# A change to a kernel

A Trainium2 kernel in raw Bass for eight cores. Each change is traced through the code before it is run; then its result is given, and at the end why.

## The inputs

From the reference program:

~~~python
kernel_name = 'mk_seq_preln_d1_jaxref_1024_4ea94b'
def setup_inputs(seed: int = 0):
    np.random.seed(seed)
    _w = jnp.asarray
    def _L0_attn_setup():
        import jax, jax.numpy as jnp
        import numpy as np
        B, T, D = (2, 2048, 1024)
        H = 16
        HD = D // H
        DL = 512
        NR = 64
        EPS = 1.1920929e-07
        def _rms_norm(x, w):
            ms = jnp.mean(jnp.square(x), axis=-1, keepdims=True)
            return x * jax.lax.rsqrt(ms + EPS) * w
        key = jax.random.key(seed)
        ks = jax.random.split(key, 10)
        s = 0.02
        return {'x': jax.random.normal(ks[0], (B, T, D), dtype=jnp.float32), 'W_DQ': jax.random.normal(ks[1], (DL, HD), dtype=jnp.float32) * s, 'W_UQ': jax.random.normal(ks[2], (HD, DL), dtype=jnp.float32) * s, 'W_DKV': jax.random.normal(ks[3], (2 * DL, HD), dtype=jnp.float32) * s, 'W_UKV': jax.random.normal(ks[4], (2 * HD, 2 * DL), dtype=jnp.float32) * s, 'W_QR': jax.random.normal(ks[5], (NR, HD), dtype=jnp.float32) * s, 'W_KR': jax.random.normal(ks[6], (NR, HD), dtype=jnp.float32) * s, 'W_O': jax.random.normal(ks[7], (HD, HD), dtype=jnp.float32) * s, 'q_norm_w': jnp.ones((HD,), dtype=jnp.float32), 'k_norm_w': jnp.ones((HD,), dtype=jnp.float32)}
    _L0_attn_in = _L0_attn_setup()
    def _L0_ffn_setup():
        import jax, jax.numpy as jnp
        import numpy as np
        N_EMBD = 1024
        N_STATE = 4096
        key = jax.random.key(seed)
        k_x, k_w1, k_b1, k_w2, k_b2 = jax.random.split(key, 5)
        x = jax.random.normal(k_x, (4, 2048, N_EMBD), dtype=jnp.float32)
        w1 = jax.random.normal(k_w1, (N_EMBD, N_STATE), dtype=jnp.float32) * (1.0 / np.sqrt(N_EMBD))
        b1 = jax.random.normal(k_b1, (N_STATE,), dtype=jnp.float32) * 0.02
        w2 = jax.random.normal(k_w2, (N_STATE, N_EMBD), dtype=jnp.float32) * (1.0 / np.sqrt(N_STATE))
        b2 = jax.random.normal(k_b2, (N_EMBD,), dtype=jnp.float32) * 0.02
        return {'x': x, 'w1': w1, 'b1': b1, 'w2': w2, 'b2': b2}
    _L0_ffn_in = _L0_ffn_setup()
    _d = {
        "L0_attn_x": _L0_attn_in["x"],
        "L0_attn_W_DQ": _L0_attn_in["W_DQ"],
        "L0_attn_W_UQ": _L0_attn_in["W_UQ"],
        "L0_attn_W_DKV": _L0_attn_in["W_DKV"],
        "L0_attn_W_UKV": _L0_attn_in["W_UKV"],
        "L0_attn_W_QR": _L0_attn_in["W_QR"],
        "L0_attn_W_KR": _L0_attn_in["W_KR"],
        "L0_attn_W_O": _L0_attn_in["W_O"],
        "L0_attn_q_norm_w": _L0_attn_in["q_norm_w"],
        "L0_attn_k_norm_w": _L0_attn_in["k_norm_w"],
        "L0_ffn_w1": _L0_ffn_in["w1"],
        "L0_ffn_b1": _L0_ffn_in["b1"],
        "L0_ffn_w2": _L0_ffn_in["w2"],
        "L0_ffn_b2": _L0_ffn_in["b2"],
    }
    _x0 = _d["L0_attn_x"]
    _d["L0_attn_x"] = jax.random.normal(jax.random.fold_in(jax.random.key(seed), 1), (32, 2048, 1024), dtype=_x0.dtype)
    del _x0
    return _d
~~~

## The kernel

This version passes the check below. Parts that the changes do not touch are left out, as marked.

~~~python
import numpy as np
import concourse.bass as bass
import concourse.mybir as mybir
from concourse.bass_utils import run_bass_kernel_spmd
from contextlib import ExitStack
F32 = mybir.dt.float32
BF16 = mybir.dt.bfloat16
AF = mybir.ActivationFunctionType
ALU = mybir.AluOpType
AX = mybir.AxisListType
B, T, D = 4, 2048, 1024
FF = 4096
H = 16
HD = 64
DL = 512
NFC = D // 128
NHC = FF // 128
NB = T // 512
NW = B * NB
NT = NW * 4
NPAIR = H // 2
# ... lines 22 to 76 stand in the diff
                    evict = None
                    continue
                yield "second", first - 1, q
                q += 1
# ... lines 81 to 102 stand in the diff
    for kind, a, k in schedule():
        if kind == "context" and k == 4 * qb_of(a) + 3:
            done.append(a)
        if kind == "slot":
            ends[a] = done
            done = []
    return ends
# ... lines 110 to 128 stand in the diff
    wdq_d = nc.dram_tensor("WDQ", [DL, HD], F32, kind="ExternalInput").ap()
    wuq_d = nc.dram_tensor("WUQ", [HD, DL], F32, kind="ExternalInput").ap()
    wdkv_d = nc.dram_tensor("WDKV", [2 * DL, HD], F32, kind="ExternalInput").ap()
# ... lines 132 to 137 left out
    w1_d = nc.dram_tensor("W1", [D, FF], F32, kind="ExternalInput").ap()
    b1_d = nc.dram_tensor("B1", [FF], F32, kind="ExternalInput").ap()
    w2_d = nc.dram_tensor("W2", [FF, D], F32, kind="ExternalInput").ap()
    b2_d = nc.dram_tensor("B2", [D], F32, kind="ExternalInput").ap()
    y_out = nc.dram_tensor("y", [B, T, D], F32, kind="ExternalOutput").ap()
    x2s = nc.dram_tensor("x2s", [B * T, D], F32, kind="Internal").ap()
    k_s = nc.dram_tensor("k_s", [B, NPAIR, 128, T], BF16, kind="Internal").ap()
    v_s = nc.dram_tensor("v_s", [B, NPAIR, 128, 16, 128], BF16, kind="Internal").ap()
    w1_s = nc.dram_tensor("w1_s", [8, 128, NFC, 512], BF16, kind="Internal").ap()
    w2_s = nc.dram_tensor("w2_s", [8, 128, 16, 256], BF16, kind="Internal").ap()
    es = ExitStack()
    with es:
# ... lines 150 to 164 left out
        b1col = sb("b1col", [128, NHC])
        bias_w = sb("bias_w", [128, 128], BF16)
        b2r = sb("b2r", [128, D], BF16)
        ps_s = ps("ps_s", [128, 1024])
        ps_t = ps("ps_t", [128, 1024])
# ... lines 170 to 172 left out
        def sem(name):
            return nc.alloc_semaphore(name)
        def sems(name, k):
            return [nc.alloc_semaphore(f"{name}{i}") for i in range(k)]
        d_w = sem("d_w")
        po_chain = sem("po_chain")
# ... lines 179 to 185 stand in the diff
        ac_lnv = sem("ac_lnv")
        ac_rstd = sem("ac_rstd")
        po_xh = sem("po_xh")
        d_xt = sems("d_xt", 2)
        d_x2l = sems("d_x2l", 2)
        dv_bs2 = sem("dv_bs2")
        dv_bn2 = sem("dv_bn2")
        ac_lnv2 = sem("ac_lnv2")
        ac_rstd2 = sem("ac_rstd2")
        po_x2h = sem("po_x2h")
        d_x2t = sems("d_x2t", 2)
        dv_ms = sem("dv_ms")
        ac_lnr = sem("ac_lnr")
        ac_rs = sem("ac_rs")
        po_xk = sem("po_xk")
        d_xq = sems("d_xq", 2)
        d_xk = sems("d_xk", 2)
        d_vs = sems("d_vs", 2)
        ac_vt = sem("ac_vt")
        ac_k3 = sem("ac_k3")
        d_ks = sems("d_ks", 2)
        d_kl = sems("d_kl", 3)
        d_vl = sems("d_vl", 2)
        pe_s = sem("pe_s")
        dv_s = sem("dv_s")
        dv_m8 = sem("dv_m8")
        dv_hi = sem("dv_hi")
# ... lines 213 to 218 stand in the diff
        ac_rl = sem("ac_rl")
        dv_cx = sem("dv_cx")
        d_cx = sems("d_cx", 2)
        d_xp = sems("d_xp", 3)
# ... lines 223 to 228 stand in the diff
        dv_y = sem("dv_y")
        d_xr = sems("d_xr", 4)
        d_o = sems("d_o", 4)
        with ExitStack() as su:
# ... lines 233 to 250 left out
            b1_raw = tb("b1_raw", [NHC, 128])
            b2_raw = tb("b2_raw", [128, D])
            b2_hi = tb("b2_hi", [128, D], BF16)
# ... lines 254 to 256 left out
            wv_t = tb("wv_t", [HD, HD])
            t1_t = tb("t1_t", [HD, HD])
        hT = sb("hT", [128, NHC * 512], BF16)
# ... lines 260 to 266 stand in the diff
            rstd = [asb(f"rstd{i}", [128, 1], F32) for i in range(2)]
            xl2 = [asb(f"xl2{i}", [128, D], F32) for i in range(2)]
            x2h = [asb(f"x2h{i}", [128, D]) for i in range(2)]
            bst2 = [asb(f"bst2{i}", [128, 12], F32) for i in range(2)]
            mv2 = [asb(f"mv2{i}", [128, 2], F32) for i in range(2)]
            lnv2 = [asb(f"lnv2{i}", [128, 1], F32) for i in range(2)]
            rstd2 = [asb(f"rstd2{i}", [128, 1], F32) for i in range(2)]
            x2T = asb("x2T", [128, NFC * 512])
            wst = [asb(f"wst{i}", [128, 4096]) for i in range(RING)]
            xr = [asb(f"xr{i}", [128, D], F32) for i in range(4)]
            k_sb = [asb(f"k_sb{i}", [128, T]) for i in range(3)]
            v_sb = [asb(f"v_sb{i}", [128, T]) for i in range(2)]
            p_t = [asb(f"p_t{i}", [128, 1024]) for i in range(4)]
            qT = [asb(f"qT{i}", [128, NFC * 512]) for i in range(2)]
            xT = asb("xT", [128, NFC * 512])
            xkT = asb("xkT", [128, NFC * 512])
            xln = [asb(f"xln{i}", [128, D], F32) for i in range(2)]
            xq = asb("xq", [128, D])
            xk = asb("xk", [128, D])
# ... lines 286 to 294 stand in the diff
            cxT = [asb(f"cxT{i}", [128, 512]) for i in range(2)]
            mcol = [asb(f"mcol{i}", [128, 32], F32) for i in range(2)]
            m8 = asb("m8", [128, 8], F32)
            mst = [asb(f"mst{i}", [128, 512]) for i in range(2)]
            mrow = [asb(f"mrow{i}", [128, 512]) for i in range(2)]
        def consumed(c):
            w, j = divmod(c, 16)
            return (pe_h, 32 * w + 4 * j + 4) if j < 8 else (pe_y, 8 * w + j - 7)
        POSET = 21
        def pool_program(g):
            g.memset(id_f[:], 0.0).then_inc(po_chain, 1)
            g.memset(tri_q[:], 0.0).then_inc(po_chain, 1)
            g.memset(tri_k[:], 0.0).then_inc(po_chain, 1)
            g.memset(aux_w[:], 0.0).then_inc(po_chain, 1)
            g.wait_ge(po_chain, 4)
            g.affine_select(out=id_f[:], in_=id_f[:], compare_op=ALU.not_equal,
                            fill=1.0, base=0, pattern=[[-1, 128]],
                            channel_multiplier=1).then_inc(po_set, 1)
            g.affine_select(out=tri_q[:], in_=tri_q[:], compare_op=ALU.is_ge,
                            fill=NEG_BIG, base=0, pattern=[[-1, 128]],
                            channel_multiplier=1).then_inc(po_set, 1)
            g.affine_select(out=tri_k[:], in_=tri_k[:], compare_op=ALU.is_ge,
                            fill=NEG_BIG, base=0, pattern=[[1, 128]],
# ... lines 318 to 340 left out
            def load_x(n):
                w, tc = divmod(n, 4)
                b, qb = divmod(w, NB)
                t0 = qb * 512 + tc * 128
                g.dma_start(out=xln[n % 2][:], in_=x_in[b, t0:t0 + 128, :]
                            ).then_inc(d_x[n % 2], 16)
            def load_k(n):
                w, p = divmod(n, NPAIR)
                b, qb = divmod(w, NB)
                i = p // 2
                g.wait_ge(d_ks[i % 2], 16 * (2 * w + i // 2 + 1))
                if n >= 3:
                    g.wait_ge(ac_ex, units_before(4 * (n - 2)))
                g.dma_start(out=k_sb[n % 3][:, 0:512 * (qb + 1)],
                            in_=k_s[b, p, :, 0:512 * (qb + 1)]).then_inc(d_kl[n % 3], 16)
            def load_v(n):
                w, p = divmod(n, NPAIR)
                b, qb = divmod(w, NB)
                g.wait_ge(d_vs[0], 16 * (2 * w + 2))
                g.wait_ge(d_vs[1], 16 * (2 * w + 2))
                if n >= 2:
                    g.wait_ge(pe_pv, units_before(4 * (n - 1)))
                g.dma_start(out=v_sb[n % 2][:, 0:512 * (qb + 1)
                                            ].rearrange("p (t f) -> p t f", f=128),
                            in_=v_s[b, p, :, 0:4 * (qb + 1), :]
                            ).then_inc(d_vl[n % 2], 16)
            def load_xp(n):
                w, p = divmod(n, NPAIR)
                b, qb = divmod(w, NB)
                if n >= 3:
                    g.wait_ge(d_x2[n % 3], 16 * (n // 3))
                g.dma_start(out=xp[n % 3][:].rearrange("p (c f) -> p c f", f=128),
                            in_=x_in[b, qb * 512:(qb + 1) * 512, p * 128:(p + 1) * 128
                                     ].rearrange("(c k) f -> k c f", k=128)
                            ).then_inc(d_xp[n % 3], 16)
            def residual(n):
                w, p = divmod(n, NPAIR)
                g.wait_ge(d_cx[n % 2], 16 * (n // 2 + 1))
                g.wait_ge(d_xp[n % 3], 16 * (n // 3 + 1))
                g.tensor_tensor(out=xp[n % 3][:], in0=xp[n % 3][:], in1=cxT[n % 2][:],
                                op=ALU.add).then_inc(po_res, 1)
                g.wait_ge(po_res, n + 1)
                g.dma_start(out=x2s[w * 512:(w + 1) * 512, p * 128:(p + 1) * 128
                                    ].rearrange("(c k) f -> k c f", k=128),
                            in_=xp[n % 3][:].rearrange("p (c f) -> p c f", f=128)
                            ).then_inc(d_x2[n % 3], 16)
# ... lines 387 to 396 stand in the diff
                g.wait_ge(d_x2l[j % 2], 16 * (j // 2 + 1))
                g.wait_ge(ac_rstd2, j + 1)
                if j >= 2:
                    g.wait_ge(d_x2t[j % 2], 16 * (j // 2))
# ... lines 401 to 413 stand in the diff
                    load_k(n + 1)
                if 0 <= n < NP and qt == 3:
                    load_v(n)
                for nt in tile_at(gs, 1):
                    normalise(nt)
                    if nt + 2 < NT:
                        g.wait_ge(po_xh, nt + 1)
# ... lines 421 to 433 stand in the diff
                    g.tensor_tensor(out=xk[:].rearrange("p (h f) -> p h f", f=HD), in0=xh_h,
                                    in1=rs_h[:, :, 1:2].to_broadcast([128, H, HD]),
# ... lines 436 to 455 stand in the diff
            sy.dma_start(out=wdq_t[:].rearrange("p (c f) -> p c f", f=HD),
                         in_=wdq_d.rearrange("(c p) f -> p c f", p=128)).then_inc(d_w, 16)
            sy.dma_start(out=wuq_t[:], in_=wuq_d).then_inc(d_w, 16)
# ... lines 459 to 471 left out
                sy.dma_start(out=b2_raw[32 * r:32 * r + 1, :],
                             in_=b2_d.rearrange("(o f) -> o f", o=1)).then_inc(d_w, 16)
            def tile_of(dst, tc):
# ... lines 475 to 492 stand in the diff
                sy.dma_start(out=xr[qr][:].rearrange("p (c f) -> p c f", f=256),
                             in_=x2s[w * 512:(w + 1) * 512, qr * 256:(qr + 1) * 256
                                     ].rearrange("(c p) f -> p c f", p=128)
                             ).then_inc(d_xr[qr], 16)
            def store(w, qr):
                b, qb = divmod(w, NB)
                sy.wait_ge(dv_y, 4 * w + qr + 1)
                sy.dma_start(out=y_out[b, qb * 512:(qb + 1) * 512, qr * 256:(qr + 1) * 256
                                       ].rearrange("(c p) f -> p c f", p=128),
# ... lines 502 to 507 stand in the diff
                    load_weights(16 * gs + 8 + k // 8 - 1 + RING)
                if kind == "evict":
                    store(gs, k)
                if kind == "first" and k >= 28:
                    fetch(gs, k - 28)
                if kind != "slot":
# ... lines 514 to 522 stand in the diff
                    if m >= 2:
                        sy.wait_ge(ac_ex, units_before(4 * (m - 1)))
                    sy.dma_start_transpose(
                        out=mrow[m % 2][:].rearrange("p (c q) -> p c q", q=128),
                        in_=mst[m % 2][:]).then_inc(d_mr[m % 2], 16)
                for m in CTX_IN.get(gs - 1, ()):
# ... lines 529 to 534 left out
                for nt in tile_at(gs, 2):
                    wn, tc = divmod(nt, 4)
                    if wn > 0:
                        sy.wait_ge(ac_k3, 4 * wn)
                    x_transpose(nt, tile_of(xT, tc))
                for wf, tc in ffn_tile_at(gs, 0):
# ... lines 541 to 549 left out
                for wf, tc in ffn_tile_at(gs, 4):
                    j = wf * 4 + tc
                    sy.wait_ge(po_x2h, j + 1)
                    if wf > 0 and tc == 0:
# ... lines 554 to 567 stand in the diff
                        sy.wait_ge(ac_ex, units_before(32 * (wn - 1)))
                    sy.dma_start_transpose(out=tile_of(qT[wn % 2], tc), in_=xq[:]
                                           ).then_inc(d_xq[nt % 2], 16)
                    if wn > 0:
                        sy.wait_ge(ac_k3, 4 * wn)
                    sy.dma_start_transpose(out=tile_of(xkT, tc), in_=xk[:]
                                           ).then_inc(d_xk[nt % 2], 16)
                for wn, p in keys_at(gs):
                    b, qb = divmod(wn, NB)
                    i = p // 2
                    sy.wait_ge(ac_k3, 4 * wn + i + 1)
                    sy.dma_start(out=k_s[b, p:p + 2, :, qb * 512:(qb + 1) * 512
# ... lines 580 to 582 left out
        def pe_program(t):
            su_a, su_b = ps_t, ps_f
# ... lines 585 to 593 left out
            t.transpose(su_a[:, 384:384 + NHC], b1_raw[:], id_f[0:NHC, 0:NHC]
# ... lines 595 to 620 left out
                     ).then_inc(pe_su, 1)
            t.wait_ge(dv_su, 4)
            t.matmul(su_b[0:HD, 512:576], wkr_t[:], t1_t[:], start=True, stop=True
# ... lines 624 to 629 stand in the diff
                return ps_t
            def score_unit(gs, ci):
                n, qt = divmod(gs, 4)
                w, p = divmod(n, NPAIR)
                qb = w % NB
                u = units_before(gs) + ci
                wd = min(512, 128 * (4 * qb + qt + 1) - ci * 512)
                if qt == 0 and ci == 0:
                    t.wait_ge(d_kl[n % 3], 16 * (n // 3 + 1))
                    if p == 0:
                        for i in range(2):
# ... lines 641 to 646 stand in the diff
                                 qT[w % 2][r0:r0 + HD, p * 512 + qt * 128:p * 512 + (qt + 1) * 128],
                                 k_sb[n % 3][r0:r0 + HD, ci * 512:ci * 512 + wd],
                                 start=True, stop=ci < qb)
                if ci == qb:
                    for hi in range(2):
                        r0 = hi * HD
                        t.matmul(ps_s[:, hi * 512 + wd - 128:hi * 512 + wd], idlo[r0:r0 + HD, :],
                                 neg_q[r0:r0 + HD, :], start=False, stop=False)
                    for hi in range(2):
                        r0 = hi * HD
                        i = t.matmul(ps_s[:, hi * 512 + wd - 64:hi * 512 + wd],
# ... lines 658 to 660 left out
            def key_block(m, kb):
                w, p = divmod(m, NPAIR)
                qb = w % NB
                q0 = max(0, kb - 4 * qb) * 128
                bank = ring_bank()
                if kb == 0:
                    t.wait_ge(d_mr[m % 2], 16 * (m // 2 + 1))
                for hi in range(2):
                    r0 = hi * HD
                    t.matmul(bank[:, hi * 512 + q0:(hi + 1) * 512], aux_w[r0:r0 + HD, :],
                             mrow[m % 2][r0:r0 + HD, q0:512], start=True, stop=False)
                for hi in range(2):
                    r0 = hi * HD
                    i = t.matmul(bank[:, hi * 512 + q0:(hi + 1) * 512],
                                 k_sb[m % 3][r0:r0 + HD, kb * 128:(kb + 1) * 128],
                                 qT[w % 2][r0:r0 + HD, p * 512 + q0:(p + 1) * 512],
                                 start=False, stop=kb < 4 * qb)
                if kb >= 4 * qb:
                    for hi in range(2):
                        r0 = hi * HD
                        c0 = hi * 512 + q0
                        t.matmul(bank[:, c0:c0 + HD], idlo[r0:r0 + HD, :],
                                 neg_k[r0:r0 + HD, HD:128], start=False, stop=False)
                    for hi in range(2):
                        r0 = hi * HD
                        c0 = hi * 512 + q0
                        i = t.matmul(bank[:, c0:c0 + 128], idhi[r0:r0 + HD, :],
                                     neg_k[r0:r0 + HD, :], start=False, stop=True)
                i.then_inc(pe_t, 1)
            def context(m, kb):
                qb = qb_of(m)
                last = 4 * qb + 3
                q0 = max(0, kb - 4 * qb) * 128
                tb_n = units_before(4 * m) + kb
# ... lines 695 to 699 left out
                for hi in range(2):
                    t.matmul(ps_pv[hi * HD:(hi + 1) * HD, q0:512],
                             v_sb[m % 2][:, kb * 128 + hi * HD:kb * 128 + (hi + 1) * HD],
                             p_t[tb_n % 4][:, hi * 512 + q0:(hi + 1) * 512],
                             start=(kb == 0), stop=(kb == last))
                for hi in range(2):
                    i = t.matmul(ps_l[hi * HD:(hi + 1) * HD, q0:512], ones_w[:],
                                 p_t[tb_n % 4][:, hi * 512 + q0:(hi + 1) * 512],
                                 start=(kb == 0), stop=(kb == last))
# ... lines 709 to 725 stand in the diff
                    for i in range(2):
                        t.wait_ge(d_xk[i], 16 * (2 * wn + 2))
                for j in range(2):
                    c0 = (p0 + j) * 512
                    t.matmul(bank[:, j * 512:(j + 1) * 512], a_bd[:], xkT[:, c0:c0 + 512],
                             start=True, stop=False)
                    i = t.matmul(bank[:, j * 512:(j + 1) * 512], b_bd[:], xT[:, c0:c0 + 512],
                                 start=False, stop=True)
                i.then_inc(pe_t, 1)
            def first_layer(w, hc):
                k = w * NHC + hc
                c = 16 * w + hc // 4
                bank = (ps_f, ps_t)[hc % 4 // 2][:, hc % 2 * 512:(hc % 2 + 1) * 512]
                if hc == 0:
                    for i in range(2):
                        t.wait_ge(d_x2t[i], 16 * (2 * w + 2))
                    if w > 0:
                        t.wait_ge(dv_y, 4 * w)
                if hc % 4 == 0:
                    t.wait_ge(d_ws[c % RING], 16 * (c // RING + 1))
                if hc == 2:
                    ring_bank()
                if hc >= 4:
                    t.wait_ge(ac_h, k - 3)
                wv = wst[c % RING][:].rearrange("p (c h) -> p c h", h=512)
                for fc in range(NFC):
                    i = t.matmul(bank, wv[:, fc, hc % 4 * 128:(hc % 4 + 1) * 128],
# ... lines 753 to 755 left out
            def second_layer(w, q):
                qr, part = divmod(q, 16)
                c = 16 * w + 8 + q // 8
                if q == 0:
                    t.wait_ge(ac_h, (w + 1) * NHC)
                if q % 8 == 0:
                    t.wait_ge(d_ws[c % RING], 16 * (c // RING + 1))
                if part == 0:
                    if qr > 0:
                        t.wait_ge(dv_y, 4 * w + qr)
                    for j in range(2):
                        r0 = j * HD
                        t.matmul(ps_f[:, j * 512:(j + 1) * 512], bias_w[r0:r0 + HD, :],
                                 b2r[r0:r0 + HD, qr * 256:(qr + 1) * 256
# ... lines 770 to 772 left out
                for kc in (2 * part, 2 * part + 1):
                    for tc in range(4):
                        i = t.matmul(ps_f[:, tc * 256:(tc + 1) * 256],
                                     hT[:, kc * 512 + tc * 128:kc * 512 + (tc + 1) * 128],
                                     wst[c % RING][:, kc % 16 * 256:(kc % 16 + 1) * 256],
                                     start=False, stop=(kc == NHC - 1 and tc % 2 == 1))
                if part % 8 == 7:
                    i.then_inc(pe_y, 1)
# ... lines 781 to 786 stand in the diff
                elif kind == "context":
                    context(a, k)
                elif kind == "first":
                    first_layer(a, k)
                    taken = ac_h, a * NHC + k + 1
# ... lines 792 to 801 stand in the diff
        def dve_program(v):
            su_a, su_b = ps_t, ps_f
            v.wait_ge(pe_su, 1)
# ... lines 805 to 807 left out
            v.tensor_copy(b1col[:], su_a[:, 384:384 + NHC]).then_inc(dv_su, 1)
# ... lines 809 to 848 left out
            def ln_stats(n, x):
                if n >= 2:
                    v.wait_ge(dv_bn, n - 1)
                for half in range(2):
                    i = v.bn_stats(out=bst[n % 2][:, half * 6:half * 6 + 6],
                                   in_=x[:, half * 512:(half + 1) * 512])
# ... lines 855 to 858 left out
                v.bn_aggr(out=mv[n % 2][:], in_=bst[n % 2][:]).then_inc(dv_bn, 1)
            def ln_stats2(j):
# ... lines 861 to 863 left out
                for half in range(2):
                    i = v.bn_stats(out=bst2[j % 2][:, half * 6:half * 6 + 6],
                                   in_=xl2[j % 2][:, half * 512:(half + 1) * 512])
# ... lines 867 to 871 left out
            def row_max(m):
                nu = qb_of(m) + 1
                v.wait_ge(dv_s, units_before(4 * m + 4))
                if m > 0:
                    v.wait_ge(dv_lo, m)
                v.tensor_reduce(out=m8[:],
                                in_=mcol[m % 2][:].rearrange("p (s c) -> p s c", c=4)[:, :, 0:nu],
                                axis=AX.X, op=ALU.max).then_inc(dv_m8, 1)
# ... lines 880 to 895 left out
            for kind, a, k in schedule():
                if kind == "score":
                    n, qt = divmod(a, 4)
                    u = units_before(a) + k
                    wd = min(512, 128 * (4 * qb_of(n) + qt + 1) - k * 512)
# ... lines 901 to 903 left out
                    v.tensor_reduce(
                        out=mcol[n % 2][:].rearrange("p (s c) -> p s c", c=4
                                                     )[:, 2 * qt:2 * qt + 2, k],
                        in_=ps_s[:].rearrange("p (h c) -> p h c", c=512)[:, :, 0:wd],
                        axis=AX.X, op=ALU.max).then_inc(dv_s, 1)
                    if qt == 0 and k == 0 and n >= 1:
                        split_max(n - 1)
                    if summed is not None:
                        divide(summed)
                        summed = None
                elif kind == "context":
                    if k == 0 and summed is not None:
                        divide(summed)
                        summed = None
                    if k == 4 * qb_of(a) + 3:
                        summed = a
                elif kind == "slot":
                    if summed is not None:
                        divide(summed)
                        summed = None
                    if 0 <= a < NSLOT and a % 4 == 3:
                        row_max(a // 4)
                    if a == NSLOT:
                        split_max(NP - 1)
                    for nt in tile_at(a, 0):
                        v.wait_ge(d_x[nt % 2], 16 * (nt // 2 + 1))
# ... lines 930 to 941 stand in the diff
                    for j in range(2):
                        i = v.tensor_tensor(out=xr[k][:, j * 512:(j + 1) * 512],
                                            in0=ps_f[:, j * 512:(j + 1) * 512],
                                            in1=xr[k][:, j * 512:(j + 1) * 512], op=ALU.add)
                    i.then_inc(dv_y, 1)
        def act_program(a):
            def ln_rstd(n):
# ... lines 949 to 953 left out
                a.activation(out=lnv[n % 2][:], in_=mv[n % 2][:, 1:2], func=AF.Ln, bias=c_lneps[:]
# ... lines 955 to 967 left out
            def exp_block(m, kb, unit):
                q0 = max(0, kb - 4 * qb_of(m)) * 128
                tb_n = units_before(4 * m) + kb
                a.wait_ge(pe_t, unit + 1)
                if tb_n >= 4:
                    a.wait_ge(pe_pv, tb_n - 3)
                a.activation(
# ... lines 975 to 988 stand in the diff
                    in_=src[:, :, :, 0:128], func=AF.Square)
                a.activation(
# ... lines 991 to 1003 stand in the diff
                a.wait_ge(pe_t, unit + 1)
                if i >= 2:
                    a.wait_ge(d_ks[i % 2], 16 * (i // 2))
                a.activation(out=kst[i % 2][:], in_=ps_t[:], func=AF.Copy
                             ).then_inc(ac_k3, 1)
            def inverse_sum(m):
                a.wait_ge(pe_pv, units_before(4 * m + 4))
# ... lines 1011 to 1015 left out
            ring = 0
            for kind, b, k in schedule():
                if kind == "block":
                    exp_block(b, k, ring)
                    ring += 1
                elif kind == "context" and k == 4 * qb_of(b) + 3:
                    inverse_sum(b)
                elif kind == "slot":
                    for nt in tile_at(b, 1):
# ... lines 1025 to 1039 stand in the diff
                    a.wait_ge(pe_h, b * NHC + k + 1)
                    if k == 0 and b > 0:
                        a.wait_ge(pe_y, 8 * b)
                    a.activation(out=hT[:, k * 512:(k + 1) * 512], in_=bank[:, c0:c0 + 512],
# ... lines 1044 to 1056 left out
def kernel(L0_attn_x, L0_attn_W_DQ, L0_attn_W_UQ, L0_attn_W_DKV, L0_attn_W_UKV,
# ... lines 1058 to 1075 left out
    return np.concatenate([r["y"] for r in res.results], axis=0)
~~~

## The check

Each version is built for the chip and then run in the instruction-level simulator with its race detector on. The run must end, and the outputs must be finite and agree with the reference within bounds. A version can fail by a data race, a semaphore race, a deadlock, NaN or inf, wrong values, a read of memory that it has not written, or a refusal by the build. The simulator fills memory that was never written with NaN and refuses most reads of bytes that still belong to an earlier tile.

## Change 1, to the kernel above

~~~diff
--- before.py
+++ after.py
@@ -22,55 +22,53 @@
 NP = NW * NPAIR
 NSLOT = NP * 4
 LAG = 6
-END = NSLOT + 26
+BURST = 20
+END = NSLOT + BURST + 1
 LN_EPS = 1e-5
 RMS_EPS = 1.1920929e-07
 NEG_BIG = -1e30
 RING = 3
-EVERY = 80
-FILL = 0.87
 def qb_of(n):
     return (n // NPAIR) % NB
 def units_before(g):
     w, s = divmod(g, 32)
     b, qb = divmod(w, NB)
     return 32 * (b * 10 + qb * (qb + 1) // 2) + s * (qb + 1)
-def first_slot(k):
-    x = EVERY * (k + 1) + 28
-    b, r = divmod(x, 10 * 32)
-    qb = max(q for q in range(NB) if 16 * q * (q + 1) <= r)
-    g = 32 * (NB * b + qb) + (r - 16 * qb * (qb + 1)) // (qb + 1)
-    return max(g, 32 * (k + 1) + 22)
+def steps_in(gs):
+    ns = qb_of(gs // 4) + 1 if 0 <= gs < NSLOT else 0
+    m = (gs - LAG) // 4
+    nk = qb_of(m) + 1 if 0 <= m < NP else 0
+    return ns, nk, max(ns, nk, 1)
 def schedule():
     late = []
     first = 0
     q = 64
     evict = None
-    credit = 0.0
+    credit = fill = 0.0
     for gs in range(-32, END):
-        ns = qb_of(gs // 4) + 1 if 0 <= gs < NSLOT else 0
+        ns, nk, steps = steps_in(gs)
         m, part = divmod(gs - LAG, 4)
-        nk = qb_of(m) + 1 if 0 <= m < NP else 0
-        for i in range(max(ns, nk, 1)):
+        for i in range(steps):
             if i < ns:
                 yield "score", gs, i
             if i < nk:
                 yield "block", m, part * nk + i
                 late.append((m, part * nk + i))
-            if len(late) > 1 or (late and nk == 0):
+            while late and (nk == 0 or len(late) > (2 if late[0][1] == 0 else 1)):
                 yield ("context",) + late.pop(0)
-            credit = min(credit + FILL, 1.9)
+            credit = min(credit + fill, 3)
             if evict is not None:
                 yield ("evict",) + evict
                 evict = None
-            elif q < 64 and credit >= 1:
+            while evict is None and q < 64 and credit >= 1:
                 yield "second", first - 1, q
                 credit -= 1
                 q += 1
                 if q % 16 == 0:
                     evict = first - 1, q // 16 - 1
         yield "slot", gs, 0
-        if first < NW - 1 and gs == first_slot(first):
+        w, s = divmod(gs, 32)
+        if s == BURST:
             while q < 64 or evict is not None:
                 if evict is not None:
                     yield ("evict",) + evict
@@ -81,22 +79,19 @@
                 if q % 16 == 0:
                     evict = first - 1, q // 16 - 1
             for hc in range(NHC):
-                yield "first", first, hc
-            first += 1
-            q = 0
-    if evict is not None:
-        yield ("evict",) + evict
-    while q < 64:
+                if w > 0:
+                    yield "first", first, hc
+                if hc % 2 == 1 and w + 1 < NW:
+                    yield "project", (w + 1) * 4 + hc // 8, hc // 2 % 4
+            if w > 0:
+                first += 1
+                q = 0
+                credit = 0.0
+                fill = 68 / sum(steps_in(g)[2] for g in range(gs + 1, gs + 33))
+    for q in range(64):
         yield "second", first - 1, q
-        q += 1
-        if q % 16 == 0:
-            yield "evict", first - 1, q // 16 - 1
-    for hc in range(NHC):
-        yield "first", first, hc
-    for q in range(64):
-        yield "second", first, q
         if q % 16 == 15:
-            yield "evict", first, q // 16
+            yield "evict", first - 1, q // 16
 def context_slots():
     ends = {}
     done = []
@@ -110,19 +105,22 @@
 CTX_IN = context_slots()
 def tile_at(g, k):
     w, s = divmod(g, 32)
-    tc, r = divmod(s - k, 5)
+    tc, r = divmod(s - k, 4)
     if r == 0 and 0 <= tc < 4 and w + 1 < NW:
         yield (w + 1) * 4 + tc
+def scaled_at(g, k):
+    w, s = divmod(g, 32)
+    if 0 <= s - BURST - 1 - k < 4 and w + 1 < NW:
+        yield (w + 1) * 4 + s - BURST - 1 - k
 def ffn_tile_at(g, k):
-    for w in range(NW):
-        start = first_slot(w) - 11 if w + 1 < NW else NSLOT + 11
-        tc, r = divmod(g - start - k, 2)
-        if r == 0 and 0 <= tc < 4:
-            yield w, tc
+    w, s = divmod(g, 32)
+    tc, r = divmod(s - 9 - k, 2)
+    if r == 0 and 0 <= tc < 4 and w > 0:
+        yield w - 1, tc
 def keys_at(g):
     w, s = divmod(g, 32)
-    if 26 <= s < 30 and w + 1 < NW:
-        yield w + 1, 2 * (s - 26)
+    if 27 <= s < 31 and w + 1 < NW:
+        yield w + 1, 2 * (s - 27)
 def build_program():
     nc = bass.Bass("TRN2", target_bir_lowering=False)
     x_in = nc.dram_tensor("x", [B, T, D], F32, kind="ExternalInput").ap()
@@ -179,7 +177,6 @@
         po_set = sem("po_set")
         pe_su = sem("pe_su")
         dv_su = sem("dv_su")
-        d_wc = sem("d_wc")
         d_x = sems("d_x", 2)
         dv_bs = sem("dv_bs")
         dv_bn = sem("dv_bn")
@@ -213,6 +210,7 @@
         dv_lo = sem("dv_lo")
         d_mr = sems("d_mr", 2)
         pe_t = sem("pe_t")
+        pe_pj = sem("pe_pj")
         ac_ex = sem("ac_ex")
         pe_pv = sem("pe_pv")
         ac_ll = sem("ac_ll")
@@ -223,6 +221,7 @@
         po_res = sem("po_res")
         d_x2 = sems("d_x2", 3)
         d_ws = sems("d_ws", RING)
+        d_sc = sems("d_sc", RING)
         pe_h = sem("pe_h")
         ac_h = sem("ac_h")
         pe_y = sem("pe_y")
@@ -260,7 +259,7 @@
         with ExitStack() as att:
             def asb(name, shape, dt=BF16):
                 return att.enter_context(nc.sbuf_tensor(name, shape, dt))
-            xh = [asb(f"xh{i}", [128, D]) for i in range(2)]
+            xh = [asb(f"xh{i}", [128, D]) for i in range(4)]
             bst = [asb(f"bst{i}", [128, 12], F32) for i in range(2)]
             mv = [asb(f"mv{i}", [128, 2], F32) for i in range(2)]
             lnv = [asb(f"lnv{i}", [128, 1], F32) for i in range(2)]
@@ -286,9 +285,9 @@
             sq = asb("sq", [128, 2 * D])
             vtok = [asb(f"vtok{i}", [128, D]) for i in range(2)]
             kst = [asb(f"kst{i}", [128, 1024]) for i in range(2)]
-            ms = asb("ms", [128, 32], F32)
-            lnr = asb("lnr", [128, 32], F32)
-            rs = asb("rs", [128, 32], F32)
+            ms = asb("ms", [128, 128], F32)
+            lnr = asb("lnr", [128, 128], F32)
+            rs = asb("rs", [128, 128], F32)
             xp = [asb(f"xp{i}", [128, 512], F32) for i in range(3)]
             rl = asb("rl", [128, 512], F32)
             cx = [asb(f"cx{i}", [128, 512]) for i in range(2)]
@@ -387,10 +386,10 @@
             def normalise(n):
                 g.wait_ge(d_x[n % 2], 16 * (n // 2 + 1))
                 g.wait_ge(ac_rstd, n + 1)
-                if n >= 2:
-                    g.wait_ge(d_xt[n % 2], 16 * (n // 2))
-                    g.wait_ge(po_xk, n - 1)
-                g.tensor_scalar(out=xh[n % 2][:], in0=xln[n % 2][:], scalar1=mv[n % 2][:, 0:1],
+                if n >= 4:
+                    g.wait_ge(d_xt[n % 2], 16 * (n // 2 - 1))
+                    g.wait_ge(po_xk, n - 3)
+                g.tensor_scalar(out=xh[n % 4][:], in0=xln[n % 2][:], scalar1=mv[n % 2][:, 0:1],
                                 scalar2=rstd[n % 2][:], op0=ALU.subtract, op1=ALU.mult
                                 ).then_inc(po_xh, 1)
             def normalise2(j):
@@ -401,13 +400,35 @@
                 g.tensor_scalar(out=x2h[j % 2][:], in0=xl2[j % 2][:], scalar1=mv2[j % 2][:, 0:1],
                                 scalar2=rstd2[j % 2][:], op0=ALU.subtract, op1=ALU.mult
                                 ).then_inc(po_x2h, 1)
+            def cast_weights(c):
+                if c >= 16:
+                    return
+                if c >= RING:
+                    g.wait_ge(d_sc[c % RING], 16 * (c // RING))
+                    g.wait_ge(*consumed(c - RING))
+                if c < 8:
+                    src = w1_d[:, c * 512:(c + 1) * 512]
+                    ne = 512
+                else:
+                    qr, half = divmod(c - 8, 2)
+                    src = w2_d[half * 2048:(half + 1) * 2048, qr * 256:(qr + 1) * 256]
+                    ne = 256
+                g.dma_start(out=wst[c % RING][:].rearrange("p (c e) -> p c e", e=ne),
+                            in_=src.rearrange("(c p) e -> p c e", p=128)
+                            ).then_inc(d_ws[c % RING], 16)
             load_x(0)
             load_x(1)
             for kind, gs, k in schedule():
+                if kind == "first" and k % 4 == 1 and gs == 0:
+                    cast_weights(k // 4 - 1 + RING)
+                if kind == "second" and k % 8 == 2 and gs == 0:
+                    cast_weights(8 + k // 8 - 1 + RING)
                 if kind != "slot":
                     continue
                 w, s = divmod(gs, 32)
                 n, qt = divmod(gs, 4)
+                if 16 <= gs < 16 + RING - 1:
+                    cast_weights(gs - 16)
                 if 1 <= n <= NP and qt == 0:
                     load_xp(n - 1)
                 if -1 <= n < NP - 1 and qt == 2:
@@ -421,13 +442,14 @@
                         load_x(nt + 2)
                 for wf, tc in ffn_tile_at(gs, 3):
                     normalise2(wf * 4 + tc)
-                for nt in tile_at(gs, 9):
-                    g.wait_ge(ac_rs, nt + 1)
+                for nt in scaled_at(gs, 0):
+                    wn, tc = divmod(nt, 4)
+                    g.wait_ge(ac_rs, wn + 1)
                     if nt >= 1:
                         g.wait_ge(d_xq[(nt - 1) % 2], 16 * ((nt - 1) // 2 + 1))
                         g.wait_ge(d_xk[(nt - 1) % 2], 16 * ((nt - 1) // 2 + 1))
-                    xh_h = xh[nt % 2][:].rearrange("p (h f) -> p h f", f=HD)
-                    rs_h = rs[:].rearrange("p (h k) -> p h k", k=2)
+                    xh_h = xh[nt % 4][:].rearrange("p (h f) -> p h f", f=HD)
+                    rs_h = rs[:, tc * 32:(tc + 1) * 32].rearrange("p (h k) -> p h k", k=2)
                     g.tensor_tensor(out=xq[:].rearrange("p (h f) -> p h f", f=HD), in0=xh_h,
                                     in1=rs_h[:, :, 0:1].to_broadcast([128, H, HD]),
                                     op=ALU.mult)
@@ -436,20 +458,6 @@
                                     op=ALU.mult).then_inc(po_xk, 1)
                 for m in CTX_IN.get(gs - 2, ()):
                     residual(m)
-                if -24 <= gs < -8:
-                    j = gs + 24
-                    if j < 8:
-                        g.dma_start(out=w1_s[j].rearrange("p c h -> c p h"),
-                                    in_=w1_d[:, j * 512:(j + 1) * 512
-                                             ].rearrange("(c p) h -> c p h", p=128)
-                                    ).then_inc(d_wc, 16)
-                    else:
-                        qr, half = divmod(j - 8, 2)
-                        g.dma_start(out=w2_s[j - 8].rearrange("p c e -> c p e"),
-                                    in_=w2_d[half * 2048:(half + 1) * 2048,
-                                             qr * 256:(qr + 1) * 256
-                                             ].rearrange("(c p) e -> c p e", p=128)
-                                    ).then_inc(d_wc, 16)
             for i in range(4):
                 g.wait_ge(d_o[i], 16 * NW)
         def sync_program(sy):
@@ -475,18 +483,31 @@
                 return dst[:].rearrange("p (c q) -> p c q", q=512)[:, :, tc * 128:(tc + 1) * 128]
             def x_transpose(n, dst):
                 sy.wait_ge(po_xh, n + 1)
-                sy.dma_start_transpose(out=dst, in_=xh[n % 2][:]).then_inc(d_xt[n % 2], 16)
+                sy.dma_start_transpose(out=dst, in_=xh[n % 4][:]).then_inc(d_xt[n % 2], 16)
+            def store_weights(c):
+                dst = w1_s[c] if c < 8 else w2_s[c - 8]
+                sy.wait_ge(d_ws[c % RING], 16 * (c // RING + 1))
+                sy.dma_start(out=dst.rearrange("p c e -> p (c e)"), in_=wst[c % RING][:]
+                             ).then_inc(d_sc[c % RING], 16)
             def load_weights(c):
-                if c >= 16 * NW:
+                if not 16 <= c < 16 * NW:
                     return
                 w, j = divmod(c, 16)
-                if c == 0:
-                    sy.wait_ge(d_wc, 16 * 16)
-                if c >= RING:
-                    sy.wait_ge(*consumed(c - RING))
+                if w == 1:
+                    for o in (c - RING, c - 16):
+                        if o < 16:
+                            sy.wait_ge(d_sc[o % RING], 16 * (o // RING + 1))
+                sy.wait_ge(*consumed(c - RING))
                 src = w1_s[j] if j < 8 else w2_s[j - 8]
                 sy.dma_start(out=wst[c % RING][:], in_=src.rearrange("p c e -> p (c e)")
                              ).then_inc(d_ws[c % RING], 16)
+            def store_values(nt):
+                wn, tc = divmod(nt, 4)
+                b, qb = divmod(wn, NB)
+                sy.wait_ge(ac_vt, 4 * nt + 4)
+                sy.dma_start(out=v_s[b, :, :, qb * 4 + tc, :].rearrange("r k f -> k r f"),
+                             in_=vtok[nt % 2][:].rearrange("p (r f) -> p r f", f=128)
+                             ).then_inc(d_vs[nt % 2], 16)
             def fetch(w, qr):
                 if w > 0:
                     sy.wait_ge(d_o[qr], 16 * w)
@@ -502,6 +523,12 @@
                              in_=xr[qr][:].rearrange("p (c f) -> p c f", f=256)
                              ).then_inc(d_o[qr], 16)
             for kind, gs, k in schedule():
+                if kind == "first" and k % 4 == 0 and gs == 0:
+                    store_weights(k // 4)
+                if kind == "second" and k % 8 == 0 and gs == 0:
+                    store_weights(8 + k // 8)
+                if kind == "project" and k == 3:
+                    store_values(gs)
                 if kind == "first" and k % 4 == 1:
                     load_weights(16 * gs + k // 4 - 1 + RING)
                 if kind == "second" and k % 8 == 2:
@@ -514,9 +541,6 @@
                     continue
                 w, s = divmod(gs, 32)
                 n, qt = divmod(gs, 4)
-                if gs == 24:
-                    load_weights(0)
-                    load_weights(1)
                 if 1 <= n <= NP and qt == 0:
                     m = n - 1
                     sy.wait_ge(dv_lo, m + 1)
@@ -554,14 +578,7 @@
                         sy.wait_ge(pe_h, wf * NHC)
                     sy.dma_start_transpose(out=tile_of(x2T, tc), in_=x2h[j % 2][:]
                                            ).then_inc(d_x2t[j % 2], 16)
-                for nt in tile_at(gs, 7):
-                    wn, tc = divmod(nt, 4)
-                    b, qb = divmod(wn, NB)
-                    sy.wait_ge(ac_vt, 4 * nt + 4)
-                    sy.dma_start(out=v_s[b, :, :, qb * 4 + tc, :].rearrange("r k f -> k r f"),
-                                 in_=vtok[nt % 2][:].rearrange("p (r f) -> p r f", f=128)
-                                 ).then_inc(d_vs[nt % 2], 16)
-                for nt in tile_at(gs, 10):
+                for nt in scaled_at(gs, 1):
                     wn, tc = divmod(nt, 4)
                     sy.wait_ge(po_xk, nt + 1)
                     if wn >= 2:
@@ -624,6 +641,7 @@
                      ).then_inc(pe_su, 1)
             t.wait_ge(dv_su, 7)
             taken = None
+            projected = None
             def ring_bank():
                 if taken is not None:
                     t.wait_ge(*taken)
@@ -641,6 +659,8 @@
                             t.wait_ge(d_xq[i], 16 * (2 * w + 2))
                 if u >= 1:
                     t.wait_ge(dv_s, u)
+                if projected is not None:
+                    t.wait_ge(*projected)
                 for hi in range(2):
                     r0 = hi * HD
                     i = t.matmul(ps_s[:, hi * 512:hi * 512 + wd],
@@ -709,17 +729,20 @@
                 i.then_inc(pe_pv, 1)
             def project(nt, r):
                 wn, tc = divmod(nt, 4)
-                bank = ring_bank()
                 if r == 0:
                     t.wait_ge(d_xt[nt % 2], 16 * (nt // 2 + 1))
+                    if tc == 0 and wn > 0:
+                        t.wait_ge(dv_s, units_before(32 * (wn - 1) + BURST + 1))
+                if 4 * nt + r > 0:
+                    t.wait_ge(ac_vt, 4 * nt + r)
                 for j in range(2):
                     c0 = (2 * r + j) * 512 + tc * 128
                     for hi in range(2):
                         r0 = hi * HD
-                        i = t.matmul(bank[:, hi * 512 + j * 192:hi * 512 + (j + 1) * 192],
+                        i = t.matmul(ps_s[:, hi * 512 + j * 192:hi * 512 + (j + 1) * 192],
                                      xT[r0:r0 + HD, c0:c0 + 128],
                                      wqkv[r0:r0 + HD, :], start=True, stop=True)
-                i.then_inc(pe_t, 1)
+                i.then_inc(pe_pj, 1)
             def keys(wn, p0):
                 bank = ring_bank()
                 if p0 == 0:
@@ -781,6 +804,10 @@
             for kind, a, k in schedule():
                 if kind == "score":
                     score_unit(a, k)
+                    projected = None
+                elif kind == "project":
+                    project(a, k)
+                    projected = ac_vt, 4 * a + k + 1
                 elif kind == "block":
                     key_block(a, k)
                     taken = ac_ex, units_before(4 * a) + k + 1
@@ -792,10 +819,6 @@
                 elif kind == "second":
                     second_layer(a, k)
                 elif kind == "slot":
-                    for r in range(4):
-                        for nt in tile_at(a, 3 + r):
-                            project(nt, r)
-                            taken = ac_vt, 4 * nt + r + 1
                     for wn, p0 in keys_at(a):
                         keys(wn, p0)
                         taken = ac_k3, 4 * wn + p0 // 2 + 1
@@ -930,12 +953,13 @@
                         ln_stats(nt, xln[nt % 2])
                     for wf, tc in ffn_tile_at(a, 2):
                         ln_stats2(wf * 4 + tc)
-                    for nt in tile_at(a, 7):
-                        v.wait_ge(ac_vt, 4 * nt + 4)
-                        if nt > 0:
-                            v.wait_ge(ac_lnr, nt)
-                        v.tensor_reduce(out=ms[:], in_=sq[:].rearrange("p (h f) -> p h f", f=HD),
-                                        axis=AX.X, op=ALU.add).then_inc(dv_ms, 1)
+                elif kind == "project" and k == 3:
+                    v.wait_ge(ac_vt, 4 * a + 4)
+                    if a % 4 == 0 and a > 0:
+                        v.wait_ge(ac_lnr, a // 4)
+                    v.tensor_reduce(out=ms[:, a % 4 * 32:(a % 4 + 1) * 32],
+                                    in_=sq[:].rearrange("p (h f) -> p h f", f=HD),
+                                    axis=AX.X, op=ALU.add).then_inc(dv_ms, 1)
                 elif kind == "evict":
                     v.wait_ge(pe_y, 8 * a + 2 * k + 2)
                     v.wait_ge(d_xr[k], 16 * (a + 1))
@@ -975,14 +999,14 @@
                     out=p_t[tb_n % 4][:].rearrange("p (h q) -> p h q", q=512)[:, :, q0:512],
                     in_=ps_t[:].rearrange("p (h q) -> p h q", q=512)[:, :, q0:512],
                     func=AF.Exp).then_inc(ac_ex, 1)
-            def projected(nt, r, unit):
-                a.wait_ge(pe_t, unit + 1)
+            def projected(nt, r):
+                a.wait_ge(pe_pj, 4 * nt + r + 1)
                 if r == 0:
                     if nt >= 1:
                         a.wait_ge(dv_ms, nt)
                     if nt >= 2:
                         a.wait_ge(d_vs[nt % 2], 16 * (nt // 2))
-                src = ps_t[:].rearrange("p (h c) -> p h c", c=512)[:, :, 0:384
+                src = ps_s[:].rearrange("p (h c) -> p h c", c=512)[:, :, 0:384
                                                   ].rearrange("p h (j e) -> p h j e", e=192)
                 a.activation(
                     out=sq[:, r * 512:(r + 1) * 512].rearrange("p (j h e) -> p h j e", h=2, e=128),
@@ -991,13 +1015,13 @@
                     out=vtok[nt % 2][:, r * 256:(r + 1) * 256].rearrange(
                         "p (j h e) -> p h j e", h=2, e=64),
                     in_=src[:, :, :, 128:192], func=AF.Copy).then_inc(ac_vt, 1)
-            def rms(nt):
-                a.wait_ge(dv_ms, nt + 1)
+            def rms(wn):
+                a.wait_ge(dv_ms, 4 * wn + 4)
+                if wn > 0:
+                    a.wait_ge(po_xk, 4 * wn)
                 a.activation(out=lnr[:], in_=ms[:], func=AF.Ln, bias=c_rmseps[:],
                              scale=1.0 / HD).then_inc(ac_lnr, 1)
-                a.wait_ge(ac_lnr, nt + 1)
-                if nt > 0:
-                    a.wait_ge(po_xk, nt)
+                a.wait_ge(ac_lnr, wn + 1)
                 a.activation(out=rs[:], in_=lnr[:], func=AF.Exp, scale=-0.5).then_inc(ac_rs, 1)
             def combined(wn, p0, unit):
                 i = 4 * wn + p0 // 2
@@ -1025,15 +1049,14 @@
                         ln_rstd(nt)
                     for wf, tc in ffn_tile_at(b, 3):
                         ln_rstd2(wf * 4 + tc)
-                    for r in range(4):
-                        for nt in tile_at(b, 3 + r):
-                            projected(nt, r, ring)
-                            ring += 1
-                    for nt in tile_at(b, 8):
-                        rms(nt)
+                    for nt in scaled_at(b, 0):
+                        if nt % 4 == 0:
+                            rms(nt // 4)
                     for wn, p0 in keys_at(b):
                         combined(wn, p0, ring)
                         ring += 1
+                elif kind == "project":
+                    projected(b, k)
                 elif kind == "first":
                     bank = (ps_f, ps_t)[k % 4 // 2]
                     c0 = k % 2 * 512
~~~

### Trace

1. The diff in order.
 - Constants: END = 512+21 = 533; `BURST = 20`; `steps_in`; `schedule` gains "project" events and ends differently.
 - `tile_at` stride 4; `scaled_at` covers s = 21+k..24+k; `ffn_tile_at` covers s = 9+k+2tc; `keys_at` covers s = 27..30.
 - Semaphores: `d_wc` out; `pe_pj` and `d_sc` x3 in.
 - SBUF: `xh` 2 to 4 (+4096 B per partition); `ms`, `lnr`, `rs` each 128 B to 512 B (+1152 B).
 - Pool: `normalise` on `xh[n % 4]`, `cast_weights`, the scaled step.
 - Sync: `store_weights`, `load_weights`, `store_values`, `scaled_at(gs, 1)`.
 - PE: `project` writes `ps_s`. DVE: the reduce moves to "project". ACT: `projected` reads `ps_s`, and `rms` runs once per window.

2. Event order over windows. NW = 16. At gs = -12 (divmod(-12,32) = (-1,20)), w+1 = 0, so only projects for tiles 0..3 are yielded. At gs = 20, w = 0: projects for tiles 4..7, no first, `first` stays 0, q stays 64. At gs = 52, w = 1: first(0,hc), then first = 1. At gs = 532, w = 16: `w + 1 < NW` is false and first(15) is yielded, so first = 16. Range end 533 includes 532. The tail yields second(15,q). Window count holds: 16 firsts.

3. Could some seconds of a window be dropped? At each BURST slot the loop drains q < 64 and any evict before the new first. The fill is 68 over the step count, with the cap at 3. An evict holds the inner while for one step only. The sum at gs = 532 covers slots 533..564, each giving at least one step, so no zero division. In the tail, q restarts at 0 and evict is None. Complete.

4. First tiles on time? Stats for `tile_at(g,0)` in window -1 fall at s = 0,4,8,12; `normalise` at s = 1,5,9,13; `x_transpose` at s = 2,6,10,14. Projects at s = 20 follow. `load_x(0)` and `load_x(1)` precede; `load_x(nt+2)` follows `normalise(nt)` with `po_xh` waited. `ln_stats` for gs = -32 finds x loaded.

5. `xh` reuse. For n = 4: wait `d_xt[0]` at least 16*(2-1) = 16, tile 0's transpose, and `po_xk` at least 1. For n = 7: `d_xt[1]` 16*(3-1) = 32, tile 3; tile 3 is the same slot. For n = 4 slot 0's reader is tile 0, count 16 on `d_xt[0]`; could tile 2's transpose contribute? Tiles 0 and 2 share `d_xt[0]` and may both be in flight, so partial sums are a question. Tile 2's transpose is issued after `po_xh >= 3`; `normalise(2)` no longer waits on tile 0's transpose, as n < 4. So the two increments to `d_xt[0]` have no wait between them on Sync unless another line gives it.

6. Is that gap closed? In the old code, `normalise(2)` waited `d_xt[0] >= 16` before `po_xh` reached 3, so tile 2's transpose was issued after tile 0's completed. Now `normalise(2)` waits `d_x[0] >= 32`, `ac_rstd >= 3`, and no `d_xt`. `x_transpose(2)` waits only `po_xh >= 3`. Between them Sync issues `x_transpose(1)` at gs = -26 on `d_xt[1]`, with no completion wait. For the first trip `wn = 0`, so the `ac_k3` wait is absent. The projects that read `d_xt` start only at gs = -12.

7. Who waits on an intermediate value? `project(0,0)` waits `d_xt[0] >= 16*(0//2+1)` = 16; `project(1,0)` waits `d_xt[1] >= 16`. Meanwhile tile 2's transpose adds to `d_xt[0]` independently. PE reaches `project(0,0)` with nothing before it in the schedule except set-up work, so this wait can be met by a mix of tile 0's and tile 2's engine increments. The Trainium skill's page on DMA says two DMAs in flight sharing one semaphore let a wait for a multiple of 16 pass before the first has fully landed. That is a wait different increments can meet.

8. Same test at n = 4. Pool waits `d_xt[0] >= 16` there; by then Pool is in window 0 at gs = 1. Before it on Pool is the scaled step (gs = -11), which waits `ac_rs >= 1`; that needs `dv_ms >= 4`, hence all sixteen projects and both `d_xt` at 32. So `d_xt[0] >= 16` is already closed there. For n = 6: 16*(3-1) = 32. Tile 4's transpose may be in flight, but `d_xt[0]` was 32 already. Closed; the exposure is the PE wait only.

9. Later windows. `project(4,0)` waits `d_xt[0] >= 48`; `normalise(6)` waits only `d_xt[0] >= 32`. The count bound is one pair behind in every window.

10. Does any other semaphore show the same? `d_x[n % 2]`: `load_x(n+2)` follows `normalise(n)`, which waits `d_x`. `d_xq` and `d_xk`: the scaled step for nt waits the predecessor's full counts. `d_vs`: ACT waits `16*(nt//2)` before vtok is refilled, and `store_values` waits `ac_vt`. `d_sc`: `cast_weights(c)` waits `16*(c//RING)`, then `store_weights(c)` needs `d_ws`. `d_ws`: c = 16 goes to slot 1, behind a `d_sc` wait and `consumed(13)`. All serial.

11. `ps_s` hand-over. `project(4,0)` waits `dv_s >= units_before(21)`, so the DVE has read all scores through slot 20. Each next project waits `ac_vt`, and the next `score_unit` waits `projected`. `sq` overwrite for nt+1 waits `dv_ms >= nt+1`'s predecessor count (`nt`). These close.

12. `rms(wn)` waits `dv_ms >= 4wn+4`, and rewrites `rs` after `po_xk >= 4wn`. The `ms` reduce in the next window waits `ac_lnr >= a//4`; tiles 5..7 follow on the DVE. `keys` follows at s = 27, after transposes at s = 22..25. Pool's casts for window 0 write `wst` from F32, which the page allows only from GpSimd, and they are issued on `g`. The cyclic waits: cast(3) needs `consumed(0)` = `pe_h >= 4`, emitted at first(0,5), after hc 3; no cycle.

13. Weighing. Growth is 5248 B per partition; the total cannot be formed, as set-up and pool lines are left out. Deadlock and data hand-overs closed. The remaining fault is steps 5 to 8: the removed `d_xt` spacing lets two transposes raise one semaphore while PE waits for the lower value. It is structural in the first window, and a detector that follows semaphore increments should report it. Tile 0's transpose may in practice land long before tile 2's is issued, but no printed wait orders them. The forecast is a semaphore race on `d_xt`.

Verdict before the run: it fails with a semaphore race (chance of passing: 23 in 100).

### Result

The version failed with a semaphore race.

~~~text
SemaphoreRace: SP (I-51988) increments semaphore 112:d_xt0 from 16 to 32 and is not ordered after PE (I-103)'s wait for it >= 16, which can be met by SP (I-51984) (incremented it to 16) and also by this update: on hardware the wait may pass after either.
~~~

## Trying a fix

Step 7 found it: I-51984 is likely tile 0's transpose, I-51988 tile 2's, and I-103 the wait for 16 in `project(0, 0)`. `normalise(n)` now counts one pair behind, so `x_transpose` itself must wait for tile n - 2 before it raises `d_xt[n % 2]` again.

~~~diff
--- before.py
+++ after.py
@@ -484,4 +484,6 @@
             def x_transpose(n, dst):
                 sy.wait_ge(po_xh, n + 1)
+                if n >= 2:
+                    sy.wait_ge(d_xt[n % 2], 16 * (n // 2))
                 sy.dma_start_transpose(out=dst, in_=xh[n % 4][:]).then_inc(d_xt[n % 2], 16)
             def store_weights(c):
~~~

Each increment of a `d_xt` semaphore now follows the full count of the one before it, so the waits in `project` and `normalise` each have one way to be met. The new wait needs only a transpose that SP issued earlier, so it adds no cycle, semaphore or byte. The four `xh` buffers stay. The risk is a second fault behind the first, in left-out waits such as those guarding `mv` and `rstd`. Chance of passing: 77 in 100.

The patched version stopped with an error in the simulator.

~~~text
RuntimeError: Attempt to update semaphore #166 d_ws1 but it's being used by a software dma
~~~

### A second try, on top of the first

The run shows the first patch removed the `d_xt0` race, and a fault which that race hid now shows. `d_ws1` is raised by software DMAs, from `cast_weights` on Pool for c = 1, 4, 7, 10 and 13, and then by SP in `load_weights(16)`, since 16 % 3 = 1. The change put both kinds of DMA on one semaphore; before it SP alone raised `d_ws`. The simulator refuses SP's update. The casts need semaphores of their own, and every reader must pick by c. Slots 0, 1 and 2 hold 6, 5 and 5 casts, so the SP count for c of 16 or more is c // 3 - (15 - c % 3) // 3, which is 1 for c = 16, 17 and 18. No other printed semaphore that the change touches mixes the two kinds.

~~~diff
--- before.py
+++ after.py
@@ -222,4 +222,5 @@
         d_x2 = sems("d_x2", 3)
         d_ws = sems("d_ws", RING)
+        d_ca = sems("d_ca", RING)
         d_sc = sems("d_sc", RING)
         pe_h = sem("pe_h")
@@ -300,4 +301,9 @@
             w, j = divmod(c, 16)
             return (pe_h, 32 * w + 4 * j + 4) if j < 8 else (pe_y, 8 * w + j - 7)
+        def filled(c):
+            r = c % RING
+            if c < 16:
+                return d_ca[r], 16 * (c // RING + 1)
+            return d_ws[r], 16 * (c // RING - (15 - r) // RING)
         POSET = 21
         def pool_program(g):
@@ -416,5 +422,5 @@
                 g.dma_start(out=wst[c % RING][:].rearrange("p (c e) -> p c e", e=ne),
                             in_=src.rearrange("(c p) e -> p c e", p=128)
-                            ).then_inc(d_ws[c % RING], 16)
+                            ).then_inc(d_ca[c % RING], 16)
             load_x(0)
             load_x(1)
@@ -489,5 +495,5 @@
             def store_weights(c):
                 dst = w1_s[c] if c < 8 else w2_s[c - 8]
-                sy.wait_ge(d_ws[c % RING], 16 * (c // RING + 1))
+                sy.wait_ge(*filled(c))
                 sy.dma_start(out=dst.rearrange("p c e -> p (c e)"), in_=wst[c % RING][:]
                              ).then_inc(d_sc[c % RING], 16)
@@ -768,5 +774,5 @@
                         t.wait_ge(dv_y, 4 * w)
                 if hc % 4 == 0:
-                    t.wait_ge(d_ws[c % RING], 16 * (c // RING + 1))
+                    t.wait_ge(*filled(c))
                 if hc == 2:
                     ring_bank()
@@ -785,5 +791,5 @@
                     t.wait_ge(ac_h, (w + 1) * NHC)
                 if q % 8 == 0:
-                    t.wait_ge(d_ws[c % RING], 16 * (c // RING + 1))
+                    t.wait_ge(*filled(c))
                 if part == 0:
                     if qr > 0:
~~~

Pool alone now raises `d_ca` and SP alone raises `d_ws`. All three printed readers take semaphore and count from `filled`. The hand-over at c = 16 to 18 still waits for `d_sc` and `consumed`, so no buffer is refilled early. The patch adds three semaphores. The remaining risk is a later fault in windows that the simulator had not reached, or a left-out user of `d_ws`; neither looks likely. Chance of passing: 82 in 100.

The patched version passed the check.

The pass bears out both cures and shows that the version fits and ends; the patched version was not run on a chip. "The run shows the first patch removed the `d_xt0` race" holds for the pair that the message named; that run stopped on another error later, and only the last one settles the later windows. The new SP wait keeps transposes n - 2 and n from overlapping; four `d_xt` semaphores would also do. The first forecast guessed at left-out waits; the second fault lay in printed lines.

## Why change 1 failed

The rule comes from the message: an increment that nothing orders after a wait, or after the increments that the wait counted, can meet that wait in their place. The Trainium skill's DMA page gives the reason on the chip: completion counts the engines one by one, so two DMAs in flight on one semaphore can reach 16 before the first has fully landed. PE could then read part of `xT` too early, and results on a chip could be wrong.

Before the change, two waits in `normalise(2)` protected these lines. One was for tile 0's count on `d_xt[0]`. The other was for `po_xk` >= 1, which lies behind tile 0's projection and so behind PE's wait. With four `xh` buffers both start at `n >= 4`.

The second fault has its own rule, again from the run: the simulator refuses an SP update of a semaphore that a software DMA, here one issued by Pool, is using. While a software DMA is using a semaphore, the other kind of DMA needs its own, even where waits put the transfers in order.

The trace in hindsight. Steps 5 to 7 decided the first result: the wait dropped for n < 4, two transposes on one semaphore, and PE's wait for 16. Step 9's count bound in later windows follows from the code; the message names only the first window. Step 6 names only the old `d_xt` wait; the old `po_xk` wait was relaxed too.

Step 10 calls `d_ws` serial. The order it gives for c = 16 holds, but it looked only at order and not at which engine issues each DMA, so it missed the second fault. Step 12 notes that the casts are issued on `g` without drawing that consequence.

Step 11 has a false index: "`sq` overwrite for nt+1 waits `dv_ms >= nt+1`'s predecessor count (`nt`)". `a.wait_ge(dv_ms, nt)` is tile nt's wait, so tile nt+1 waits for nt+1. The overwrite is still closed.

Step 13's growth recounts to 4096 + 1152 = 5248 B. The total that it could not form fits, since the patched version keeps these buffers and passed. That pass also bears out that the schedule of steps 2 and 3 ends without a deadlock.

To carry over. When a change deepens a buffer ring and relaxes its reuse wait, check that each DMA semaphore indexed along with it still has only one DMA in flight, or that each wait on it for less than the total of those in flight is ordered before the next DMA that raises it, or that the later DMAs are ordered after all the increments that the wait counts. When a change moves some of a ring's DMAs to another engine, check also that no semaphore is raised by both Pool's software DMAs and SP.
